# A change to a kernel

A Trainium2 kernel in raw Bass. Each change is traced through the code before it is run; then its result is given, and at the end why.

## The inputs

From the reference program:

~~~python
kernel_name = 'mk_seq_postln_d1_jaxref_r8_bd0da1'
_drawn_inputs = setup_inputs
def setup_inputs(seed: int=0):
    np.random.seed(seed)
    _w = jnp.asarray
    def _L0_attn_setup():
        import jax, jax.numpy as jnp
        import numpy as np
        B, T, D, H = (4, 256, 128, 16)
        HD = D // H
        EPS = 1e-05
        NEG = 10000000000.0
        key = jax.random.key(seed)
        k1, k2, k3 = jax.random.split(key, 3)
        return {'target': jax.random.normal(k1, (B, T, D), dtype=jnp.float32), 'w_qkv': jax.random.normal(k2, (D, 3 * D), dtype=jnp.float32) * 0.02, 'w_proj': jax.random.normal(k3, (D, D), dtype=jnp.float32) * (0.02 / np.sqrt(24.0)), 'b_proj': jnp.zeros((D,), dtype=jnp.float32), 'ln_gamma': jnp.ones((D,), dtype=jnp.float32), 'ln_beta': jnp.zeros((D,), dtype=jnp.float32)}
    _L0_attn_in = _L0_attn_setup()
    def _L0_ffn_setup():
        import jax, jax.numpy as jnp
        import numpy as np
        B, S, D, E, F = (2, 128, 128, 14, 256)
        key = jax.random.key(seed)
        k0, k1, k2, k3 = jax.random.split(key, 4)
        h = jax.random.normal(k0, (B, S, D), jnp.float32)
        gate_w = jax.random.normal(k1, (E, D), jnp.float32) * 0.02
        w1 = jax.random.normal(k2, (E, D, F), jnp.float32) * (1.0 / np.sqrt(D).astype(np.float32))
        b1 = jnp.zeros((E, F), jnp.float32)
        w2 = jax.random.normal(k3, (E, F, D), jnp.float32) * (1.0 / np.sqrt(F).astype(np.float32))
        b2 = jnp.zeros((E, D), jnp.float32)
        return {'h': h, 'gate_w': gate_w, 'w1': w1, 'b1': b1, 'w2': w2, 'b2': b2}
    _L0_ffn_in = _L0_ffn_setup()
    _d = {'L0_attn_target': _L0_attn_in['target'], 'L0_attn_w_qkv': _L0_attn_in['w_qkv'], 'L0_attn_w_proj': _L0_attn_in['w_proj'], 'L0_attn_b_proj': _L0_attn_in['b_proj'], 'L0_attn_ln_gamma': _L0_attn_in['ln_gamma'], 'L0_attn_ln_beta': _L0_attn_in['ln_beta'], 'L0_ffn_gate_w': _L0_ffn_in['gate_w'], 'L0_ffn_w1': _L0_ffn_in['w1'], 'L0_ffn_b1': _L0_ffn_in['b1'], 'L0_ffn_w2': _L0_ffn_in['w2'], 'L0_ffn_b2': _L0_ffn_in['b2']}
    _x0 = _d['L0_attn_target']
    _d['L0_attn_target'] = jax.random.normal(jax.random.fold_in(jax.random.key(seed), 1), (16, 256, 128), dtype=_x0.dtype)
    del _x0
    return _d
def setup_inputs(seed=0):
    import zlib
    import numpy as np
    out = dict(_drawn_inputs(seed))
    spreads = {'L0_attn_b_proj': (0.0, 0.1),
     'L0_attn_ln_gamma': (1.0, 0.2),
     'L0_attn_ln_beta': (0.0, 0.1),
     'L0_ffn_b1': (0.0, 0.349),
     'L0_ffn_b2': (0.0, 0.1)}
    factors = {'L0_attn_w_qkv': 8.0, 'L0_attn_w_proj': 8.0}
    for name, (base, spread) in spreads.items():
        noise = np.random.default_rng([zlib.crc32(name.encode()), seed]).standard_normal(out[name].shape)
        drawn = base * np.exp(spread * noise) if base else spread * noise
        out[name] = jnp.asarray(drawn.astype(out[name].dtype))
    for name, factor in factors.items():
        out[name] = (out[name] * factor).astype(out[name].dtype)
    return out
~~~

## The kernel

This version passes the check below. Parts that the changes do not touch are left out, as marked.

~~~python
from contextlib import ExitStack
import concourse.bass as bass
from concourse import mybir
F32 = mybir.dt.float32
BF16 = mybir.dt.bfloat16
U32 = mybir.dt.uint32
I32 = mybir.dt.int32
ALU = mybir.AluOpType
ACT = mybir.ActivationFunctionType
X = mybir.AxisListType.X
P = 128
H = 16
EPS = 1e-5
NEG = -1e30
def after(eng, sem, count):
    if not isinstance(count, int) or count > 0:
        eng.wait_ge(sem, count)
def transformer_layer(nc, x, w_qkv, w_proj, b_proj, ln_gamma, ln_beta, gate_w, w1, b1, w2, b2, out):
    B, T, D = x.shape
    E, _, F = w1.shape
    HD = D // H
    SCALE = float(HD) ** -0.5
    TT = T // P
    NT = B * TT
    FC = F // P
    NP = H // 2
    TILE = P // 2
    SHIFT = 6
    R = 4
    assert D == P and T == 2 * P and H * HD == P
    N = B * T
    REGION = N + P
    ROW = D + 1
    XR = 6
    TILES = -(-(2 * N // P + E - 1) // XR) * XR
    PADS = TT + 1
    HR = 3
    YR = 10
    EXPERT_BITS = 4
    BLOCK_BITS = 10
    assert E <= 1 << EXPERT_BITS and EXPERT_BITS * XR <= 24
    assert 17 * (E - 1) < 1 << 8 and REGION // P == 33
    assert REGION % P == 0 and E * (REGION // P) < 1 << BLOCK_BITS and XR % 2 == 0
    def on(s):
        return not isinstance(s, int) or 0 <= s < B
    def early(t):
        return t < 3
    def is_tile(s):
        return not isinstance(s, int) or 0 <= s < TILES
    sorted_rows = nc.dram_tensor("sorted_rows", (E * REGION + P, ROW), F32, kind="Internal").ap()
    results = nc.dram_tensor("results", (2 * N, D), F32, kind="Internal").ap()
    x_tiles = x.rearrange("b (i p) d -> b p i d", p=P)
    out_chunks = out.rearrange("(c b) (i p) d -> c p (b i) d", b=2, p=P)
    with ExitStack() as ctx:
        def sb(name, shape, dt=F32):
            return ctx.enter_context(nc.sbuf_tensor(name, shape, dt))
        def ps(name, shape, dt=F32):
            return ctx.enter_context(nc.psum_tensor(name, shape, dt))
        def sem(name):
            return ctx.enter_context(nc.semaphore(name))
        ident = sb("ident", [P, P])
# ... lines 62 to 80 left out
        earlier = sb("earlier", [P, P], BF16)
# ... lines 82 to 89 left out
        xin = sb("xin", [P, R, TT, D])
# ... lines 91 to 94 left out
        xT = flat[:, R * TT * H * 32:R * TT * H * 32 + R * T].rearrange("p (r q) -> p r q", r=R)
# ... lines 96 to 133 left out
        both = sb("both", [P, 2, TT + 1, E], BF16)
# ... lines 135 to 156 left out
        CH = 2 * TT
        NCH = NT // CH
# ... lines 159 to 175 left out
        neg_mean3 = sb("neg_mean3", [P, 2, CH])
        rstd3 = sb("rstd3", [P, 2, CH])
        S = [ps(f"S{i}", [P, 1024]) for i in range(2)]
        M = [ps(f"M{i}", [P, 512]) for i in range(2)]
        O = ps("O", [P, 512])
        G = ps("G", [P, 512])
        M1_bf = M[1][:, :].bitcast(BF16)
        acc = [G, O, *(S[i // 2][:, (i % 2) * 512:(i % 2) * 512 + CH * D] for i in range(4)), *M]
        hidden = [S[i // FC][:, (i % FC) * 512:(i % FC) * 512 + P] for i in range(2 * FC)]
        wqk_in = sem("wqk_in")
        weights_in = sem("weights_in")
        experts_in = sem("experts_in")
        consts = sem("consts")
# ... lines 189 to 198 left out
        x_in = [sem(f"x_in{i}") for i in range(R)]
# ... lines 200 to 202 left out
        xT_ready = sem("xT_ready")
        xT_copied = sem("xT_copied")
        qk_ready = sem("qk_ready")
        h_split = sem("h_split")
        rest_left = sem("rest_left")
# ... lines 208 to 218 left out
        exp_done = sem("exp_done")
        masked = sem("masked")
        pv_done = sem("pv_done")
        o_copied = sem("o_copied")
# ... lines 223 to 229 left out
        y_ready = sem("y_ready")
# ... lines 231 to 291 left out
        def run(eng, body):
            for t in range(B + 6):
                body(t, t % R, t // R)
        def run_tiles(eng, body):
            for s in range(TILES + 5):
                body(s, s % XR, s // XR)
        def x3(c, i):
            return x2_all[:, 2 * c + i // TT, (i % TT) * D:(i % TT) * D + D]
        def run_chunks(eng, *stages):
            def body(c, half):
                for lag, stage in stages:
                    if 0 <= c - lag < NCH:
                        stage(c - lag, (half - lag) % 2)
            for c in range(NCH + 4):
                body(c, c % 2)
        M_UNITS = []
# ... lines 308 to 313 left out
        NM = len(M_UNITS)
        def m_units(u):
            return range(max(0, 2 * u - 1), min(NM, 2 * u + 1))
        def s_unit(t, u):
            return (t - 3, u - 2) if u >= 2 else (t - 4, u + NP - 2)
        def pv_quad(t, u):
            return {2: (t - 4, 2), 3: (t - 4, 3), 5: (t - 3, 0), 7: (t - 3, 1)}.get(u)
        def stack_count(t):
            return 16 * (12 + 14 * (t // R))
        def wait_apart(eng, sem, count, *more):
            if not isinstance(count, int):
                count = eng.to_reg(count)
            elif count <= 0:
                return
            eng.wait_ge(weights_in, 80)
            for s in (sem, *more):
                eng.wait_ge(s, count)
        def zeroed(stack):
            return stack.rearrange("p h q -> p (h q)").bitcast(U32)
        ACT_PADS = E // 4
        def pad_experts(eng, some):
            for e in some:
                at = eng.value_load(pad_row[0:1, e:e + 1], min_val=0, max_val=E * REGION - PADS * P)
                eng.dma_start(sorted_rows[bass.ds(at, PADS * P)].rearrange("(p j) d -> p j d", j=PADS),
                              pad[:, :, :]).then_inc(padded, 16)
        def experts_of(eng, turn):
            return eng.value_load(expert_word[0:1, bass.ds(turn, 1)], min_val=0, max_val=(1 << EXPERT_BITS * XR) - 1)
        def expert(word, q):
            return ((word >> EXPERT_BITS * q) & ((1 << EXPERT_BITS) - 1)).with_bounds(min_val=0, max_val=E - 1)
        block = ctx.enter_context(nc.Block())
        @block.sync
        def _(sp):
            sp.dma_start(xin[:, 0], x_tiles[0]).then_inc(x_in[0], 16)
            sp.dma_start(wqk_raw[:, :], w_qkv).then_inc(wqk_in, 16)
            for i in range(1, R):
                sp.dma_start(xin[:, i], x_tiles[i]).then_inc(x_in[i], 16)
            sp.dma_start(gate_raw[:, :], gate_w).then_inc(weights_in, 16)
            sp.dma_start(wproj[:, :], w_proj).then_inc(weights_in, 16)
            for to, row in ((bproj_all, b_proj), (gamma_all, ln_gamma), (beta_all, ln_beta)):
                sp.dma_start(to[:, :], row.rearrange("(o d) -> o d", o=1).broadcast_to([P, D])).then_inc(weights_in, 16)
            def load_experts(t):
                by_expert = experts[:, :].rearrange("p (e n) -> p e n", e=E)
                w2_parts = [(by_expert[:, :, AT_W2 + c * D:AT_W2 + c * D + D], w2[:, c * P:c * P + P].rearrange("e f d -> f e d"))
                            for c in range(FC)]
                b1_parts = [(by_expert[:, :, AT_B1 + c], b1[:, c * P:c * P + P].rearrange("e f -> f e")) for c in range(FC)]
                b2_part = (by_expert[:, :, AT_B2:AT_W2], b2.rearrange("(o e) d -> o e d", o=1).broadcast_to([P, E, D]))
                w1_part = (by_expert[:, :, 0:F], w1.rearrange("e d f -> d e f"))
                with nc.allow_non_contiguous_dma(reason="small"):
                    for to, part in {4: [w1_part], 5: w2_parts, 6: [b2_part, *b1_parts]}[t]:
                        sp.dma_start(to, part).then_inc(experts_in, 16)
            def body(t, r, lap):
                if t + 1 >= R and on(t + 1):
                    after(sp, xT_ready, t + 2 - R)
                    sp.dma_start(xin[:, (r + 1) % R], x_tiles[t + 1]).then_inc(x_in[(r + 1) % R], 16)
                if on(t - 3):
                    after(sp, residuals, 2 * (t - 3 - R + 1))
                    sp.dma_start(xres[:, (r - 3) % R], x_tiles[t - 3]).then_inc(xres_in[(r - 3) % R], 16)
                if on(t):
                    after(sp, s_ready, NP * (t + 1 - R))
                    if t < R:
# ... lines 374 to 376 left out
                        for a in range(2):
                            sp.dma_start(k_stack[TILE * a + SHIFT:TILE * a + SHIFT + 2, t],
                                         shift_ones[0:2, None, :].broadcast_to([2, NP, T])).then_inc(stack_ones[t], 16)
                    else:
                        for a in range(2):
                            sp.dma_start(q_stack[TILE * a + SHIFT:TILE * a + SHIFT + 2, r],
                                         zeros_bf[0:2, None, :].broadcast_to([2, NP, T])).then_inc(stacked[r], 16)
                    sp.wait_ge(h_split, t + 1)
                    for n in (0, 1, 3):
                        sp.dma_start(q_stack[n:P:HD, r], part_h[:, r, 0]).then_inc(stacked[r], 16)
                    for n in (0, 2, 4) if not early(t) else ():
                        sp.dma_start(k_stack[n:P:HD, r], part_h[:, r, 1]).then_inc(stacked[r], 16)
                    sp.wait_ge(m_split, t + 1)
                    for n in (2, 5):
                        sp.dma_start(q_stack[n:P:HD, r], part_m[:, r, 0]).then_inc(stacked[r], 16)
                    for n in (1, 5) if not early(t) else ():
                        sp.dma_start(k_stack[n:P:HD, r], part_m[:, r, 1]).then_inc(stacked[r], 16)
                    sp.wait_ge(l_split, t + 1)
                    sp.dma_start(q_stack[4:P:HD, r], part_l[:, r, 0]).then_inc(stacked[r], 16)
                    if not early(t):
                        sp.dma_start(k_stack[3:P:HD, r], part_l[:, r, 1]).then_inc(stacked[r], 16)
                if on(t - 2) and not early(t):
                    sp.wait_ge(shift_copied, t - 1)
                    b = (r - 2) % R
                    for w in range(2):
                        sp.dma_start(q_stack[SHIFT + w:P:TILE, b], shift_t[w * 2 * NP * TT:(w + 1) * 2 * NP * TT, b]).then_inc(shifted, 16)
                if 4 <= t <= 6:
                    load_experts(t)
# ... lines 405 to 414 left out
            def load_rows(s, q, turn):
                if is_tile(s):
                    if q % 2 == 0:
                        blocks[0] = sp.value_load(block_word[0:1, bass.ds(turn * (XR // 2) + q // 2, 1)], min_val=0,
                                                  max_val=(1 << 2 * BLOCK_BITS) - 1)
                    n = (blocks[0] >> BLOCK_BITS * (q % 2)) & ((1 << BLOCK_BITS) - 1)
                    n = n.with_bounds(min_val=0, max_val=E * (REGION // P))
                    wait_apart(sp, rows_turned, s - XR + 1, ids_copied)
                    sp.dma_start(rows[:, q], sorted_rows[bass.ds(n * P, P)]).then_inc(rows_in[q], 16)
# ... lines 424 to 430 left out
            def store(c, half):
                wait_apart(sp, fin_done, c + 1)
                sp.dma_start(out_chunks[c], fin[:, half]).then_inc(out_sent[half], 16)
# ... lines 434 to 437 left out
        def _(pool):
            pool.memset(ident[:, :], 0.0).then_inc(consts, 1)
            pool.memset(minus_half[:, :], -0.5).then_inc(consts, 1)
            pool.wait_ge(consts, 2)
            pool.affine_select(out=ident[:, :], in_=ident[:, :], compare_op=ALU.not_equal, fill=1.0, base=0,
                               pattern=[[-1, P]], channel_multiplier=1).then_inc(consts, 1)
            pool.wait_ge(consts, 3)
            pool.tensor_copy(ident_bf[:, :], ident[:, :]).then_inc(consts, 1)
            pool.memset(zeroed(k_stack[:, 0]), 0).then_inc(keys_zeroed[0], 1)
            pool.memset(shift_ones[:, :], 1.0).then_inc(shift_consts, 1)
            pool.memset(zeros_bf[:, :], 0.0).then_inc(shift_consts, 1)
            def folded_masks():
                for mask in (mask_m, mask_s, mask_m1, mask_s1):
                    pool.memset(mask[:, :, :], 0.0).then_inc(masks, 1)
                pool.wait_ge(masks, 4)
                for a, keys, queries in ((0, mask_m, mask_s), (1, mask_m1, mask_s1)):
                    pool.affine_select(out=keys[:, :, :], in_=keys[:, :, :], compare_op=ALU.is_ge, fill=NEG, base=TILE * a,
                                       pattern=[[-TILE, 2], [1, P]], channel_multiplier=-1).then_inc(masks, 1)
                    pool.affine_select(out=queries[:, :, :], in_=queries[:, :, :], compare_op=ALU.is_ge, fill=NEG, base=-TILE * a,
                                       pattern=[[TILE, 2], [-1, P]], channel_multiplier=1).then_inc(masks, 1)
            def zero_keys(some):
                for i in some:
                    pool.memset(zeroed(k_stack[:, i]), 0).then_inc(keys_zeroed[i], 1)
# ... lines 461 to 474 left out
            zero_keys([1])
            def body(t, r, lap):
                for u in range(NP):
                    if u == 4 and on(t - 5):
# ... lines 479 to 486 left out
                    if on(s) and n % 2 == 0:
                        pool.wait_ge(exp_done, NP * s + n + 1)
                        for at in (0, T):
                            diag = probs[:, n, :].rearrange("p (a q) -> p a q", a=2)[:, :, at:at + P]
# ... lines 491 to 530 left out
            def send(s, q, turn):
                if is_tile(s - 5):
                    slot = (s - 5) % YR
                    pool.wait_ge(y_biased, s - 4)
                    pool.indirect_dma_start(results, bass.IndirectOffsetOnAxis(ap=y_rows[:, slot, D:ROW].bitcast(U32), axis=0),
                                            y_rows[:, slot, 0:D], None, bounds_check=2 * N - 1, oob_is_err=False).then_inc(sent[slot], 16)
            run_tiles(pool, send)
            def add_up(c, half):
                pool.wait_ge(clipped_done, c + 1)
                residual = x2_all[:, bass.ts(c, 2), :].rearrange("p b (i d) -> p (b i) d", d=D)
                pool.tensor_tensor(residual, clipped[:, half], residual, ALU.add).then_inc(x3_done, 1)
            def invert(c, half):
                after(pool, fin_done, c - 1)
                pool.wait_ge(moe_var, c + 1)
                pool.tensor_tensor(rstd3[:, half], var_eps3[:, half], minus_half[:, :], ALU.pow).then_inc(moe_rstd, 1)
                wait_apart(pool, moe_rstd, c + 1)
                pool.tensor_tensor(minus_mean[:, half], neg_mean3[:, half], rstd3[:, half], ALU.mult).then_inc(minus_mean_done, 1)
            run_chunks(pool, (1, add_up), (2, invert))
        @block.scalar
        def _(act):
            act.wait_ge(consts, 4)
            act.activation(warm[:, :], minus_half[:, 0:1], ACT.Exp).then_inc(warmed, 1)
            def body(t, r, lap):
                for u in range(NP):
                    s, n = s_unit(t, u)
                    if on(s):
                        act.wait_ge(s_ready, NP * s + n + 1)
                        after(act, pv_done, 4 * s - 4 + n // 2 + 1)
                        act.activation(probs[:, n].rearrange("p (a q) -> p a q", a=2),
                                       S[n % 2][:, :].rearrange("p (a q) -> p a q", a=2)[:, :, 0:T + P], ACT.Exp,
                                       scale=SCALE).then_inc(exp_done, 1)
                    if u == 1 and on(t) and not early(t):
                        act.wait_ge(xT_ready, t + 1)
                        act.copy(xT[:, r], G[:, 0:T]).then_inc(xT_copied, 1)
                    if u == (0 if early(t) else 2) and on(t):
                        act.wait_ge(qk_ready, t + 1)
                        if t >= R:
                            act.wait_ge(stacked[r], stack_count(t - R))
                        act.copy(part_h[:, r], G[:, :].rearrange("p (w q) -> p w q", w=2)).then_inc(h_split, 1)
                    if u == (0 if early(t) else 3) and on(t):
                        act.wait_ge(rest_left, t + 1)
                        act.copy(part_m[:, r], rest[:, :, :]).then_inc(m_split, 1)
                    if u == 0 and on(t) and early(t):
                        act.wait_ge(keys_zeroed[t], 1)
                        act.wait_ge(h_split, t + 1)
                        for n in (0, 2, 4):
                            act.dma_start(k_stack[n:P:HD, r], part_h[:, r, 1]).then_inc(stacked[r], 16)
                        act.wait_ge(m_split, t + 1)
                        for n in (1, 5):
                            act.dma_start(k_stack[n:P:HD, r], part_m[:, r, 1]).then_inc(stacked[r], 16)
                        act.wait_ge(l_split, t + 1)
                        act.dma_start(k_stack[3:P:HD, r], part_l[:, r, 1]).then_inc(stacked[r], 16)
                    if u == 3 and on(t - 4):
                        act.wait_ge(pv_done, 4 * (t - 3))
                        after(act, o_turned, 2 * (t - 4))
                        act.copy(heads_t[:, 2:4], O[:, :].rearrange("p (k q) -> p k q", k=2)).then_inc(o_copied, 1)
                    if u == 4 and on(t) and not early(t):
                        act.wait_ge(v_ready, t + 1)
                        act.copy(v_aug[:, r, :, :, 0:HD],
                                 O[:, 0:T].rearrange("p (i h d) -> p i h d", i=TT, h=H)).then_inc(v_copied, 1)
                    if u == 5 and on(t - 5):
                        act.wait_ge(centred2, t - 4)
                        after(act, scattered[(r - 5) % R], 16 * 2 * TT * ((t - 5) // R))
                        after(act, x2_kept, t - 5)
                        for i in range(TT):
                            last = act.activation(x2[:, (r - 5) % R, 0, i, 0:D], ys[:, i], ACT.Identity, bias=centre2[:, i:i + 1],
                                                  scale=rstd2[:, i:i + 1])
# ... lines 598 to 602 left out
                    if u == 6 and on(t - 5):
                        act.wait_ge(x2T_ready, t - 4)
                        act.copy(x2T[:, (r - 5) % R], M[0][:, 0:T]).then_inc(x2T_copied, 1)
                    if u == 6 and on(t - 4):
                        act.wait_ge(on_turned, t - 3)
                        act.copy(heads_n_t[:, :], G[:, 0:T]).then_inc(on_copied, 1)
                    if u == 7 and on(t - 2):
                        act.wait_ge(shift_turned, t - 1)
                        after(act, shifted, 32 * (t - 1 - R))
                        act.copy(shift_t[:, (r - 2) % R], M1_bf[0:2 * H * TT, 0:P]).then_inc(shift_copied, 1)
                        if early(t):
                            act.wait_ge(shift_copied, t - 1)
                            b = (r - 2) % R
                            for w in range(2):
                                act.dma_start(q_stack[SHIFT + w:P:TILE, b], shift_t[w * 2 * NP * TT:(w + 1) * 2 * NP * TT, b]).then_inc(shifted, 16)
                    if u == 7 and on(t - 5):
                        act.wait_ge(x2_done, t - 4)
                        act.copy(x2[:, (r - 5) % R, 1, :, 0:D], x2[:, (r - 5) % R, 0, :, 0:D]).then_inc(x2_twice, 1)
                        act.copy(x2_all[:, t - 5].rearrange("p (i d) -> p i d", i=TT), x2[:, (r - 5) % R, 0, :, 0:D]).then_inc(x2_kept, 1)
                    if u == 7 and t == B + 4:
                        pad_experts(act, range(ACT_PADS, 2 * ACT_PADS))
                    if u == 7 and on(t - 3):
                        act.wait_ge(pv_done, 4 * (t - 3) + 2)
                        after(act, o_turned, 2 * (t - 3))
                        act.copy(heads_t[:, 0:2], O[:, :].rearrange("p (k q) -> p k q", k=2)).then_inc(o_copied, 1)
            run(act, body)
            act.wait_ge(diff_done, 1)
            act.activation(exp2[:, :], diff[:, :], ACT.Exp).then_inc(exp2_done, 1)
            def layers(s, q, turn):
                if is_tile(s):
                    act.wait_ge(rows_turned, s + 1)
                    after(act, h_ready, FC * (s - HR + 1))
                    act.copy(rows_t[:, s % HR], (G, O)[s % 2][:, 0:P]).then_inc(rows_copied, 1)
                if is_tile(s - 2):
                    after(act, layer2_done, s - 2 - HR + 1)
# ... lines 638 to 648 left out
                if 0 <= n < 2 * NT:
                    act.activation(diag[:, n], ident[:, :], ACT.Copy, scale=wgt[:, n // 2, n % 2:n % 2 + 1]).then_inc(diag_done, 1)
            run_tiles(act, layers)
            def finish(c, half):
                act.wait_ge(minus_mean_done, c + 1)
                after(act, out_sent[half], 8 * (c - half))
                for i in range(CH):
                    last = act.activation(fin[:, half, i], x3(c, i), ACT.Identity, bias=minus_mean[:, half, i:i + 1],
                                          scale=rstd3[:, half, i:i + 1])
                last.then_inc(fin_done, 1)
            run_chunks(act, (3, finish))
        @block.vector
        def _(dve):
# ... lines 662 to 688 left out
            def masks_below():
                dve.wait_ge(masks, 8)
                rows = slice(TILE, P)
                dve.tensor_copy(mask_m[rows], mask_m1[rows]).then_inc(folded, 1)
                dve.tensor_copy(mask_s[rows], mask_s1[rows]).then_inc(folded, 1)
                dve.wait_ge(gate_turned, 1)
                dve.tensor_copy(gate_t[:, :], M[0][:, 0:E]).then_inc(consts_v, 1)
            def split(t, r):
                dve.wait_ge(h_split, t + 1)
                after(dve, l_split, t)
                dve.tensor_tensor(rest[:, :, :], G[:, :].rearrange("p (w q) -> p w q", w=2), part_h[:, r],
                                  ALU.subtract).then_inc(rest_left, 1)
                if t == 0:
                    masks_below()
            def keep_values(t, r):
                dve.wait_ge(v_ready, t + 1)
                dve.tensor_copy(v_aug[:, r, :, :, 0:HD],
                                O[:, 0:T].rearrange("p (i h d) -> p i h d", i=TT, h=H)).then_inc(v_copied, 1)
            def body(t, r, lap):
                if on(t) and early(t):
                    dve.wait_ge(xT_ready, t + 1)
                    dve.tensor_copy(xT[:, r], G[:, 0:T]).then_inc(xT_copied, 1)
                    split(t, r)
                    if t < 2:
                        keep_values(t, r)
                def reduce(i):
                    if not on(t - 2):
                        return
                    half, a, g0, ng = M_UNITS[i]
                    dve.wait_ge(m_ready, NM * (t - 2) + i + 1)
                    if i == 0:
                        after(dve, shift_made, t - 4)
                    dve.tensor_reduce(row_max[:, (r - 2) % R, a, g0:g0 + ng, half],
                                      M[a][:, :].rearrange("p (h k) -> p h k", h=ng), X, ALU.max).then_inc(m_reduced, 1)
                def turned_heads(i):
                    return G[:, :].rearrange("p (h c) -> p h c", h=H)
                def invert_sums(i):
                    dve.wait_ge(o_turned, 2 * (t - 4) + i + 1)
                    dve.reciprocal(inv_sum[:, i], turned_heads(i)[:, :, HD]).then_inc(inverted, 1)
                def normalise_heads(i):
                    dve.wait_ge(inverted, 2 * (t - 4) + i + 1)
                    after(dve, on_turned, t - 4)
                    dve.tensor_tensor(heads[:, i].rearrange("p (h d) -> p h d", h=H), turned_heads(i)[:, :, 0:HD],
                                      inv_sum[:, i, :, None].broadcast_to([P, H, HD]), ALU.mult).then_inc(o_normed, 1)
# ... lines 733 to 740 left out
                if on(t - 5):
                    dve.wait_ge(y_ready, t - 4)
                    for i in range(TT):
                        dve.bn_stats(stats[:, i], y[:, i]).then_inc(stats_done, 1)
# ... lines 745 to 770 left out
                if on(t - 6):
                    dve.wait_ge(rank_read, t - 5)
                    n = (r - 6) % R
                    with nc.allow_low_precision("whole numbers"):
                        dve.tensor_reduce(row_no[:, n * 2 * TT:(n + 1) * 2 * TT],
                                          row_chosen[:, :, :, :].rearrange("p i k e -> p (i k) e"), X, ALU.add).then_inc(row_ready, 1)
                reduce(4)
                if t == B + 4:
                    dve.wait_ge(counts_ready, 1)
                    dve.tensor_tensor(pad_row[:, :], G[:, 0:E], region_at[:, :], ALU.add).then_inc(pad_rows_done, 1)
                if on(t) and not early(t):
                    split(t, r)
                reduce(5)
                reduce(6)
                if on(t - 5):
                    dve.wait_ge(ys_done, t - 4)
                    for i in range(TT):
                        dve.bn_stats(stats2[:, i], ys[:, i]).then_inc(stats2_done, 1)
# ... lines 789 to 791 left out
                    wait_apart(dve, stats2_done, (2 * TT) * (t - 5) + TT)
                    for i in range(TT):
                        dve.bn_aggr(moments2[:, i], stats2[:, i]).then_inc(stats2_done, 1)
                if on(t - 4):
                    invert_sums(0)
                reduce(8)
                if t == 2:
                    keep_values(t, r)
                if on(t - 4):
                    normalise_heads(0)
                reduce(9)
                if on(t - 4):
                    invert_sums(1)
                reduce(10)
# ... lines 806 to 828 left out
                if on(t - 4):
# ... lines 830 to 832 left out
                    dve.tensor_tensor(y[:, :, :], G[:, 0:T].rearrange("p (i d) -> p i d", i=TT), x_bproj[:, :, :],
                                      ALU.add).then_inc(y_ready, 1)
            run(dve, body)
            dve.wait_ge(iotas, 4)
# ... lines 837 to 901 left out
            def clip(c, half):
                dve.wait_ge(acc_done, c + 1)
                after(dve, x3_done, c - 1)
                dve.tensor_scalar(clipped[:, half], acc[c][:, :].rearrange("p (i d) -> p i d", d=D), 100.0, -100.0,
                                  ALU.min, ALU.max).then_inc(clipped_done, 1)
# ... lines 907 to 921 left out
        def _(pe):
# ... lines 923 to 943 left out
            def maxima(t, r, i):
                half, a, g0, ng = M_UNITS[i]
                keys = P * (half + 1)
                b = (r - 2) % R
                if i == 0:
                    if t == 2:
                        pe.wait_ge(folded, 4)
                        pe.wait_ge(consts_v, 2)
                    pe.wait_ge(stacked[b], stack_count(t - 2))
                    if t - 2 < R:
                        pe.wait_ge(stack_ones[b], 32)
                    if on(t - 6):
                        pe.wait_ge(index_done, TT * (t - 5))
                if i == 1 and on(t - 3):
                    pe.wait_ge(shift_copied, t - 2)
                after(pe, m_reduced, NM * (t - 2) + i - 1)
                rows = slice(TILE * a, TILE * a + TILE)
                bank = M[a]
                for j in range(ng):
                    pe.matmul(bank[:, j * keys:j * keys + keys], q_stack[rows, b, g0 + j, half * P:half * P + P],
                              k_stack[rows, b, g0 + j, 0:keys], start=(j == 0), stop=False, skip_group_check=True)
                for c in range(2):
                    diag = bank[:, :].rearrange("p (h k) -> p h k", h=ng)[:, :, keys - P + TILE * c:keys - P + TILE * c + TILE]
                    last = pe.matmul(diag, mask_m[rows, c], ident_fold[rows, None, :].broadcast_to([TILE, ng, TILE]), start=False,
                                     stop=(c == 1), skip_group_check=True)
                last.then_inc(m_ready, 1)
            def values(t, r, s, k):
                pe.wait_ge(masked, NP // 2 * s + k + 1)
                pe.wait_ge(exp_done, NP * s + 2 * k + 2)
                if k == 0:
                    pe.wait_ge(v_copied, s + 1)
                    if t == 3:
                        pe.wait_ge(consts_p, 2)
                if k % 2 == 0:
                    after(pe, o_copied, 2 * s + k // 2)
                b = s % R
                at = (k % 2) * T
                for half, of, nq in ((0, 0, T), (1, T, P)):
                    for j in range(4):
                        h = 4 * k + j
                        last = pe.matmul(O[32 * j:32 * j + 32, at + T - nq:at + T], v_aug[:, b, half, h],
                                         probs[:, h // 2, (h % 2) * (T + P) + of:(h % 2) * (T + P) + of + nq],
                                         start=(half == 0), stop=(half == 1), skip_group_check=True)
                last.then_inc(pv_done, 1)
            def turn_heads(t, i):
                for k in range(4):
                    last = pe.transpose(G[:, k * P:k * P + P], heads_t[:, k, i * P:i * P + P], ident[:, :])
                last.then_inc(o_turned, 1)
            def turn_x(t, r, lap):
                if on(t - 5):
                    pe.wait_ge(y_ready, t - 4)
                elif on(t - 1):
                    pe.wait_ge(rest_left, t)
                pe.wait_ge(x_in[r], 16 * (lap + 1))
                for i in range(TT):
                    last = pe.transpose(G[:, i * P:i * P + P], xin[:, r, i], ident[:, :])
                last.then_inc(xT_ready, 1)
            def project(t, r):
                pe.wait_ge(xT_copied, t + 1)
                if t == 0:
                    pe.wait_ge(consts_v, 1)
                for w in range(2):
                    last = pe.matmul(G[:, w * T:w * T + T], wqk[:, w], xT[:, r], start=True, stop=True)
                last.then_inc(qk_ready, 1)
            def body(t, r, lap):
                for u in range(NP):
                    s, n = s_unit(t, u)
                    if on(s):
# ... lines 1012 to 1017 left out
                        last.then_inc(gate_ready, 1)
                    if u == 7 and on(t - 2):
                        pe.wait_ge(shift_made, t - 1)
                        pe.transpose(M1_bf[0:2 * H * TT, 0:P], shift[:, (r - 2) % R].rearrange("p w a g i -> p (w a g i)"),
                                     ident_bf[:, :]).then_inc(shift_turned, 1)
                    if u == 0 and on(t) and early(t):
                        turn_x(t, r, lap)
                        project(t, r)
                        if t == 0:
                            pe.wait_ge(weights_in, 80)
                            pe.transpose(M[0][:, 0:E], gate_raw[:, :], ident[0:E, 0:E]).then_inc(gate_turned, 1)
                    if u == 2 and on(t) and not early(t):
                        project(t, r)
                    for i in m_units(u) if on(t - 2) else ():
                        if i == 2 and on(t) and not early(t):
                            turn_x(t, r, lap)
                        maxima(t, r, i)
                    if u == 1 and on(t - 6):
                        pe.wait_ge(both_done, t - 5)
                        pe.wait_ge(seen_done, t - 5)
                        if on(t - 4):
                            pe.wait_ge(o_copied, 2 * (t - 4) + 1)
                        q = (t - 6) % 2
                        rank = O[:, 0:TT * E].rearrange("p (i e) -> p i e", i=TT)
# ... lines 1042 to 1047 left out
                        pe.matmul(rank, earlier[:, :], both[:, q, 0:TT], start=False, stop=True,
                                  skip_group_check=True).then_inc(rank_ready, 1)
                    if u == 2 and t == B + 4:
                        pe.wait_ge(seen_done, B)
                        pe.wait_ge(y_ready, B)
                        pe.matmul(G[:, 0:E], ones_bf[:, :], seen[(B - 1) % 2], start=True, stop=True).then_inc(counts_ready, 1)
                    if u == 4 and on(t - 4):
                        pe.wait_ge(o_copied, 2 * (t - 3))
                        if on(t):
                            pe.wait_ge(rest_left, t + 1)
                        elif on(t - 5):
                            pe.wait_ge(y_ready, t - 4)
                        turn_heads(t, 0)
                    if u == 4 and on(t):
                        if on(t - 4):
                            pe.wait_ge(o_copied, 2 * (t - 3))
                        if on(t - 1):
                            pe.wait_ge(v_copied, t)
                        pe.wait_ge(xT_copied, t + 1)
                        for i in range(TT):
                            last = pe.matmul(O[:, i * P:i * P + P], xT[:, r, i * P:i * P + P], wqk_raw[:, 2 * D:3 * D],
                                             start=True, stop=True)
                        last.then_inc(v_ready, 1)
                    if u == 5 and on(t - 4):
                        pe.wait_ge(o_normed, 2 * (t - 4) + 1)
                        turn_heads(t, 1)
                    if pv_quad(t, u) and on(pv_quad(t, u)[0]):
                        if u == 2 and on(t - 6):
                            pe.wait_ge(rank_read, t - 5)
                        if u == 5 and on(t):
                            pe.wait_ge(v_copied, t + 1)
                        values(t, r, *pv_quad(t, u))
                    if u == 6 and on(t - 5):
                        pe.wait_ge(x2_done, t - 4)
                        if on(t - 2):
                            pe.wait_ge(m_reduced, NM * (t - 1) - 1)
                        after(pe, index_done, TT * (t - 5))
                        for i in range(TT):
                            last = pe.transpose(M[0][:, i * P:i * P + P], x2[:, (r - 5) % R, 0, i, 0:D], ident[:, :])
                        last.then_inc(x2T_ready, 1)
                    if u == 6 and on(t - 4):
# ... lines 1089 to 1107 left out
            pe.wait_ge(experts_in, 96)
            pe.wait_ge(o_copied, 2 * B)
            pe.wait_ge(exp_done, NP * B)
            pe.wait_ge(m_reduced, NM * B)
            def layers(s, q, turn):
                if is_tile(s):
                    pe.wait_ge(rows_in[q], 16 * (turn + 1))
                    after(pe, rows_copied, s - 1)
                    pe.transpose((G, O)[s % 2][:, 0:P], rows[:, q, 0:D], ident[:, :]).then_inc(rows_turned, 1)
                if is_tile(s - 2):
                    pe.wait_ge(rows_copied, s - 1)
# ... lines 1119 to 1151 left out
_INS = ['L0_attn_target', 'L0_attn_w_qkv', 'L0_attn_w_proj', 'L0_attn_b_proj', 'L0_attn_ln_gamma', 'L0_attn_ln_beta',
        'L0_ffn_gate_w', 'L0_ffn_w1', 'L0_ffn_b1', 'L0_ffn_w2', 'L0_ffn_b2']
_OUTS = [((16, 256, 128), 'float32')]
def kernel(**inputs):
# ... lines 1156 to 1161 left out
    for name in _INS:
        a = _np.ascontiguousarray(inputs[name])
        arrays[f"in_{name}_dram"] = a
        args.append(nc.dram_tensor(f"in_{name}_dram", a.shape, _mybir.dt.from_np(a.dtype), kind="ExternalInput").ap())
    for i, (shape, dtype) in enumerate(_OUTS):
        dt = _mybir.dt.from_np(_np.dtype(dtype))
        args.append(nc.dram_tensor(f"out_{i}_dram", shape, dt, kind="ExternalOutput").ap())
# ... lines 1169 to 1173 left out
~~~

## The check

Each version is built for the chip and then run in the instruction-level simulator with its race detector on. The run must end, and the outputs must be finite and agree with the reference within bounds. A version can fail by a data race, a semaphore race, a deadlock, NaN or inf, wrong values, a read of memory that it has not written, or a refusal by the build. The simulator fills memory that was never written with NaN and refuses most reads of bytes that still belong to an earlier tile.

## Change 1, to the kernel above

~~~diff
--- before.py
+++ after.py
@@ -44,6 +44,8 @@
     def on(s):
         return not isinstance(s, int) or 0 <= s < B
     def early(t):
+        return t < 2
+    def beside(t):
         return t < 3
     def is_tile(s):
         return not isinstance(s, int) or 0 <= s < TILES
@@ -179,6 +181,7 @@
         M = [ps(f"M{i}", [P, 512]) for i in range(2)]
         O = ps("O", [P, 512])
         G = ps("G", [P, 512])
+        turned_x = S[1][:, :].rearrange("p (i q) -> p i q", i=2)[:, :, T + P:512]
         M1_bf = M[1][:, :].bitcast(BF16)
         acc = [G, O, *(S[i // 2][:, (i % 2) * 512:(i % 2) * 512 + CH * D] for i in range(4)), *M]
         hidden = [S[i // FC][:, (i % FC) * 512:(i % FC) * 512 + P] for i in range(2 * FC)]
@@ -384,18 +387,18 @@
                     sp.wait_ge(h_split, t + 1)
                     for n in (0, 1, 3):
                         sp.dma_start(q_stack[n:P:HD, r], part_h[:, r, 0]).then_inc(stacked[r], 16)
-                    for n in (0, 2, 4) if not early(t) else ():
+                    for n in (0, 2, 4) if not beside(t) else ():
                         sp.dma_start(k_stack[n:P:HD, r], part_h[:, r, 1]).then_inc(stacked[r], 16)
                     sp.wait_ge(m_split, t + 1)
                     for n in (2, 5):
                         sp.dma_start(q_stack[n:P:HD, r], part_m[:, r, 0]).then_inc(stacked[r], 16)
-                    for n in (1, 5) if not early(t) else ():
+                    for n in (1, 5) if not beside(t) else ():
                         sp.dma_start(k_stack[n:P:HD, r], part_m[:, r, 1]).then_inc(stacked[r], 16)
                     sp.wait_ge(l_split, t + 1)
                     sp.dma_start(q_stack[4:P:HD, r], part_l[:, r, 0]).then_inc(stacked[r], 16)
-                    if not early(t):
+                    if not beside(t):
                         sp.dma_start(k_stack[3:P:HD, r], part_l[:, r, 1]).then_inc(stacked[r], 16)
-                if on(t - 2) and not early(t):
+                if on(t - 2) and not beside(t):
                     sp.wait_ge(shift_copied, t - 1)
                     b = (r - 2) % R
                     for w in range(2):
@@ -559,18 +562,15 @@
                         act.activation(probs[:, n].rearrange("p (a q) -> p a q", a=2),
                                        S[n % 2][:, :].rearrange("p (a q) -> p a q", a=2)[:, :, 0:T + P], ACT.Exp,
                                        scale=SCALE).then_inc(exp_done, 1)
-                    if u == 1 and on(t) and not early(t):
-                        act.wait_ge(xT_ready, t + 1)
-                        act.copy(xT[:, r], G[:, 0:T]).then_inc(xT_copied, 1)
-                    if u == (0 if early(t) else 2) and on(t):
+                    if u == (0 if early(t) else 1) and on(t):
                         act.wait_ge(qk_ready, t + 1)
                         if t >= R:
                             act.wait_ge(stacked[r], stack_count(t - R))
                         act.copy(part_h[:, r], G[:, :].rearrange("p (w q) -> p w q", w=2)).then_inc(h_split, 1)
-                    if u == (0 if early(t) else 3) and on(t):
+                    if u == (0 if early(t) else 2) and on(t):
                         act.wait_ge(rest_left, t + 1)
                         act.copy(part_m[:, r], rest[:, :, :]).then_inc(m_split, 1)
-                    if u == 0 and on(t) and early(t):
+                    if u == (0 if early(t) else 2) and on(t) and beside(t):
                         act.wait_ge(keys_zeroed[t], 1)
                         act.wait_ge(h_split, t + 1)
                         for n in (0, 2, 4):
@@ -588,6 +588,9 @@
                         act.wait_ge(v_ready, t + 1)
                         act.copy(v_aug[:, r, :, :, 0:HD],
                                  O[:, 0:T].rearrange("p (i h d) -> p i h d", i=TT, h=H)).then_inc(v_copied, 1)
+                    if u == 4 and on(t + 1) and not early(t + 1):
+                        act.wait_ge(xT_ready, t + 2)
+                        act.copy(xT[:, (r + 1) % R].rearrange("p (i q) -> p i q", i=TT), turned_x).then_inc(xT_copied, 1)
                     if u == 5 and on(t - 5):
                         act.wait_ge(centred2, t - 4)
                         after(act, scattered[(r - 5) % R], 16 * 2 * TT * ((t - 5) // R))
@@ -610,7 +613,7 @@
                         act.wait_ge(shift_turned, t - 1)
                         after(act, shifted, 32 * (t - 1 - R))
                         act.copy(shift_t[:, (r - 2) % R], M1_bf[0:2 * H * TT, 0:P]).then_inc(shift_copied, 1)
-                        if early(t):
+                        if beside(t):
                             act.wait_ge(shift_copied, t - 1)
                             b = (r - 2) % R
                             for w in range(2):
@@ -709,8 +712,7 @@
                     dve.wait_ge(xT_ready, t + 1)
                     dve.tensor_copy(xT[:, r], G[:, 0:T]).then_inc(xT_copied, 1)
                     split(t, r)
-                    if t < 2:
-                        keep_values(t, r)
+                    keep_values(t, r)
                 def reduce(i):
                     if not on(t - 2):
                         return
@@ -774,12 +776,12 @@
                     with nc.allow_low_precision("whole numbers"):
                         dve.tensor_reduce(row_no[:, n * 2 * TT:(n + 1) * 2 * TT],
                                           row_chosen[:, :, :, :].rearrange("p i k e -> p (i k) e"), X, ALU.add).then_inc(row_ready, 1)
+                if on(t) and not early(t):
+                    split(t, r)
                 reduce(4)
                 if t == B + 4:
                     dve.wait_ge(counts_ready, 1)
                     dve.tensor_tensor(pad_row[:, :], G[:, 0:E], region_at[:, :], ALU.add).then_inc(pad_rows_done, 1)
-                if on(t) and not early(t):
-                    split(t, r)
                 reduce(5)
                 reduce(6)
                 if on(t - 5):
@@ -795,8 +797,6 @@
                 if on(t - 4):
                     invert_sums(0)
                 reduce(8)
-                if t == 2:
-                    keep_values(t, r)
                 if on(t - 4):
                     normalise_heads(0)
                 reduce(9)
@@ -989,19 +989,26 @@
                 for k in range(4):
                     last = pe.transpose(G[:, k * P:k * P + P], heads_t[:, k, i * P:i * P + P], ident[:, :])
                 last.then_inc(o_turned, 1)
-            def turn_x(t, r, lap):
-                if on(t - 5):
-                    pe.wait_ge(y_ready, t - 4)
-                elif on(t - 1):
-                    pe.wait_ge(rest_left, t)
-                pe.wait_ge(x_in[r], 16 * (lap + 1))
+            def turn_x(t):
+                if early(t):
+                    if on(t - 1):
+                        pe.wait_ge(rest_left, t)
+                    to = G[:, 0:T].rearrange("p (i q) -> p i q", i=TT)
+                else:
+                    to = turned_x
+                    pe.wait_ge(xT_copied, t)
+                pe.wait_ge(x_in[t % R], 16 * (t // R + 1))
                 for i in range(TT):
-                    last = pe.transpose(G[:, i * P:i * P + P], xin[:, r, i], ident[:, :])
+                    last = pe.transpose(to[:, i], xin[:, t % R, i], ident[:, :])
                 last.then_inc(xT_ready, 1)
             def project(t, r):
                 pe.wait_ge(xT_copied, t + 1)
                 if t == 0:
                     pe.wait_ge(consts_v, 1)
+                if on(t - 5):
+                    pe.wait_ge(y_ready, t - 4)
+                elif on(t - 1):
+                    pe.wait_ge(rest_left, t)
                 for w in range(2):
                     last = pe.matmul(G[:, w * T:w * T + T], wqk[:, w], xT[:, r], start=True, stop=True)
                 last.then_inc(qk_ready, 1)
@@ -1021,16 +1028,14 @@
                         pe.transpose(M1_bf[0:2 * H * TT, 0:P], shift[:, (r - 2) % R].rearrange("p w a g i -> p (w a g i)"),
                                      ident_bf[:, :]).then_inc(shift_turned, 1)
                     if u == 0 and on(t) and early(t):
-                        turn_x(t, r, lap)
+                        turn_x(t)
                         project(t, r)
                         if t == 0:
                             pe.wait_ge(weights_in, 80)
                             pe.transpose(M[0][:, 0:E], gate_raw[:, :], ident[0:E, 0:E]).then_inc(gate_turned, 1)
-                    if u == 2 and on(t) and not early(t):
-                        project(t, r)
                     for i in m_units(u) if on(t - 2) else ():
                         if i == 2 and on(t) and not early(t):
-                            turn_x(t, r, lap)
+                            project(t, r)
                         maxima(t, r, i)
                     if u == 1 and on(t - 6):
                         pe.wait_ge(both_done, t - 5)
@@ -1068,6 +1073,9 @@
                             last = pe.matmul(O[:, i * P:i * P + P], xT[:, r, i * P:i * P + P], wqk_raw[:, 2 * D:3 * D],
                                              start=True, stop=True)
                         last.then_inc(v_ready, 1)
+                    if u == 4 and on(t + 1) and not early(t + 1):
+                        after(pe, exp_done, NP * (t - 3) + 2)
+                        turn_x(t + 1)
                     if u == 5 and on(t - 4):
                         pe.wait_ge(o_normed, 2 * (t - 4) + 1)
                         turn_heads(t, 1)
~~~

### Trace

1. The hunks, in diff order.
 - `early` becomes `t < 2`; `beside` is `t < 3`.
 - `turned_x` is new: S[1], columns 384:512 of each of its two banks.
 - SP: the key DMAs and the shift DMAs switch to `beside`.
 - ACT: the xT copy leaves u=1; part_h moves to u=1, part_m to u=2; the key DMAs of t=2 move to u=2; a copy of `turned_x` into slot (r+1)%R is added at u=4; the shift DMAs use `beside`.
 - DVE: `keep_values` runs for t<2 only; `split` moves ahead of `reduce(4)`.
 - PE: `turn_x(t)` writes G or `turned_x`; `project` takes over the G waits and moves to i==2, in u=1; `turn_x(t+1)` is added at u=4.

2. Who handles t=2? For keys, SP issues none for `beside(2)`, and ACT issues 3+2+1 at u=2, the same six DMAs as before. For values, DVE stops at t=1, and ACT at u=4 now meets `not early(2)` and copies v. PE waits `v_copied, t` before the next V matmul, so the DVE and ACT increments stay ordered. For xT, DVE makes counts 1 and 2 and ACT makes count 3 from `turn_x(2)`, which first waits `xT_copied, 2`. No increment is lost or doubled. Pool lines that may use `early` are left out.

3. First trips of the new pipeline. At t=1, u=4 PE evaluates `after(pe, exp_done, 8*(1-3)+2)`, which is negative and skipped. It waits `xT_copied` 2 and `x_in[2]` 16, transposes into `turned_x`, and xT_ready becomes 3. ACT at t=1, u=4 waits for 3 and copies into xT[:, 2]. At t=2, u=1, `m_units(1)` is range(1, 3), so i==2 occurs and `project(2)` waits `xT_copied` 3. At t=2, u=4 the same happens for tile 3, and no scores exist yet because `s_unit(2, u)` gives s=-1 or lower.

4. Does `project` overwrite live data in G? At t=2 to 4 it waits `rest_left` t, after the split's last read. From t=5 it waits `y_ready` t-4, which follows the last G use of the previous trip among the printed lines. At u=4 `turn_heads(t, 0)` still waits `rest_left, t+1`. G is ordered.

5. Could the moved waits make a cycle? DVE now needs h_split t+1 before `reduce(4)`. ACT gives it at u=1 after qk_ready, which PE gives before `maxima(t, r, 2)`. That needs only `xT_copied` t+1, made on the previous trip, and the G waits. ACT's part_m at u=2 needs rest_left, so DVE must pass `reduce(3)`; `maxima` 3 at PE u=2 needs at most two earlier reductions. PE at u=4 waits exp_done 8(t-3)+2, made at ACT u=3, whose printed waits go back to earlier PE work. No cycle shows in the printed lines.

6. Are the new operands legal? `to[:, i]` is 128 fp32 columns inside one bank: S[1] is two banks of 512, and 384:512 stays in bank i. The ACT copy reads PSUM fp32 and writes SBUF with shapes [P, 2, 128] on both sides. The xT slot (t+1)%4 was last read by tile t-3's matmuls, earlier in PE order, and xT_ready follows them.

7. Is the write of `turned_x` clear of ACT's read of S[1] by exp? At t=3, u=3 PE does scores (0, 1) in S[1]; u=4 does (0, 2) in S[0]. `exp_done` 8*0+2 = 2 means exps n=0 and n=1 are done, so S[1] is idle when the transposes land.

8. Is ACT's read of `turned_x` clear of the next PE write to S[1]? At t=3, u=4 PE issues `turn_x(4)`; the loop goes to u=5, where `s_unit(3, 5)` = (0, 3). By `S[n % 2]` on the exp side, those scores lie in S[1], in columns 0:384 of both banks. ACT at u=4 performs, in order, exp n=2, the v copy, then
`act.copy(xT[:, (r + 1) % R].rearrange(...), turned_x)` after `xT_ready` 5. PE's next printed wait on `xT_copied` 5 is in `project(4)`, at t=4, u=1. Nothing printed lies between `turn_x(4)` and the scores of u=5.

9. The score function and its call are left out. Could an unchanged wait there give the order? The copy's own increment makes xT_copied 5. In the version that passes, that count came only at t=4, u=1, so a wait for it before scores (0, 3) could not have been present. The order would otherwise have to come from an ACT event after the copy. The next ACT work is u=5's exp (0, 3), which waits `s_ready` 4, made by these very scores; later ACT events queue behind it. Earlier events such as exp n=1 or n=2 precede the copy and prove nothing about it. Hence no usable wait in the unseen lines can order the pair.

10. Do disjoint columns excuse it? The PSUM page of the Trainium skill says a TensorE write and a ScalarE read on one bank × quadrant collide even at different addresses, with an error and wrong data, and advises guarding by bank. Both accesses span all the quadrants or their rows: `turned_x` is read on all 128 partitions, and the exp shows scores on all 128 as well. Both banks of S[1] are shared.

11. Does the overlap really occur? The scores follow the transposes directly in the PE queue. Their old-buffer condition, exp n=1, was already waited for by the added `after`. ACT starts its 256-column read only after the last transpose has completed, so the score matmuls fall in the same window. The pattern repeats every trip to t=14, where `turn_x(15)` is followed by scores (11, 3).

12. The other direction also needs checking: at t=1 and t=2 the copy is followed by scores in S[1] no earlier than t=3, u=3, after `project(3)` waited `xT_copied` 4. Those two trips are ordered.

13. Weighing. Steps 2 to 7 leave the tile handover, G, the counts and the operands sound. The fault is step 8: PE scores n=3 write S[1]'s banks while ACT may still be reading `turned_x` there, first at t=3. The columns differ, so values could stay right in a model that sees only bytes; the remaining doubt is whether the detector works by bank. The forecast is a PSUM bank conflict reported as a data race.

Verdict before the run: it fails with a data race (chance of passing: 12 in 100).

### Result

The version failed with a data race.

~~~text
PsumBankConflict: PSUM bank conflict (core 0): Activation READ(S1) and the earlier PE WRITE(S1) both use PSUM bank 2, partitions 0-31, and nothing orders them: the earlier instruction is PE instruction #147 and engine Activation is only synchronized with PE instructions through #140.
Prior Instruction I-8095 :  PE Matmult out=[dt.float32@S1_set+64:[[1024, 128], [256, 2], [1, 64]]] in=[dt.bfloat16@ident_fold_set:[[64, 64], [0, 2], [1, 64]], dt.bfloat16@mask_s_set+128:[[256, 64], [1, 128]]] start_tensor_calc=False stop_tensor_calc=True tile_size=(64, 128) tile_position=(0, 0) 
Current Instruction I-3196 : ACT TensorCopy wait:S[xT_ready]>=5 out=[dt.float32@diag_set+4096:[[8192, 128], [1, 256]]] in=[dt.float32@S1_set+384:[[1024, 128], [512, 2], [1, 128]]]  update:S[xT_copied]++1
~~~

## Trying a fix

Step 8 found it: PE #147 is the `mask_s` matmul of scores (0, 3), and Activation's copy after `xT_ready` 5 is synchronized only through #140. A repair can hold those scores until `xT_copied` t+2; the slot after `turn_x(t + 1)` covers every trip.

~~~diff
--- before.py
+++ after.py
@@ -1077,4 +1077,5 @@
                         after(pe, exp_done, NP * (t - 3) + 2)
                         turn_x(t + 1)
+                        pe.wait_ge(xT_copied, t + 2)
                     if u == 5 and on(t - 4):
                         pe.wait_ge(o_normed, 2 * (t - 4) + 1)
~~~

The scores of u=5 now follow ACT's finished read of both banks of `S[1]`. ACT's printed waits up to that copy need only earlier trips, DVE's `rest_left`, Pool's `l_split` at t=2, or PE work queued before the new wait, so no cycle shows. The count t+2 holds from t=1 to t=14. The remaining risk is a later fault in left-out lines, such as Pool or DVE code that depends on `early`; that risk looks small. Chance of passing: 85 in 100.

The patched version passed the check.

The run confirms that `pe.wait_ge(xT_copied, t + 2)` cures the fault without deadlock; no chip ran it. PE gives up issuing u=5's scores during ACT's copy. At `t=1` and `t=2` the wait exceeds the need: S[1]'s next scores come at `t=3`. A wait directly before the u=5 scores would also serve. The forecast's "need only" omits `keys_zeroed[t]` and the `l_split` wait of `t=1`; crediting `l_split` to Pool guessed at left-out lines.

## Why change 1 failed

The deciding rule is on the PSUM page of the Trainium skill: a TensorE write that overlaps a ScalarE read in time, on one bank and quadrant, raises an error and mostly gives wrong reads, even at disjoint columns. A chip would be exposed too. Before the change the turned tile lay in G, and `project` waited for its copy before PE wrote G again; S[1] then held no turned tile beside its scores.

The trace in hindsight. Step 8 decided it: the scores of u=5 follow `turn_x(4)` in the PE queue with no wait on the copy. Step 9 argued about the left-out score code from the count's timing in the passing kernel, and the message, which says that nothing orders the two accesses, bears it out. Step 13's doubt is settled: the detector works by bank. The message shows a missing order, not the overlap in time of step 11, and only for one trip. The patched version puts the wait on every trip to `t=14`, so its pass does not show that the fault repeated.

To carry over. When a change parks a second tile in unused columns of a PSUM bank, check that any two accesses by different engines to one bank and quadrant, reads included, are ordered, here the copy of that tile and the next TensorE write, because disjoint columns of one bank and quadrant still collide.
